# A change to a kernel

A Trainium2 kernel in raw Bass. Each change is traced through the code before it is run; then its result is given, and at the end why.

## The inputs

The reference program's inputs, by name, type and shape:

~~~text
L0_attn_x: float32 [2, 2048, 256]
L0_attn_means: float32 [8, 256]
L0_attn_prompt_weight: float32 [16, 256]
L0_attn_x_proj_weight: float32 [64, 256]
L0_attn_dt_projs_weight: float32 [256, 32]
L0_attn_dt_projs_bias: float32 [256]
L0_attn_A_logs: float32 [256, 16]
L0_attn_Ds: float32 [256]
L0_ffn_w_gate: float32 [256, 8]
L0_ffn_w1: float32 [8, 256, 512]
L0_ffn_w3: float32 [8, 256, 512]
L0_ffn_w2: float32 [8, 512, 256]
~~~

## The kernel

This version passes the check below. Parts that the changes do not touch are left out, as marked.

~~~python
from contextlib import ExitStack
import concourse.bass as bass
from concourse import mybir
F32 = mybir.dt.float32
U32 = mybir.dt.uint32
I32 = mybir.dt.int32
ALU = mybir.AluOpType
ACT = mybir.ActivationFunctionType
AX = mybir.AxisListType.X
P = 128
BATCH, LEN, D = 2, 2048, 256
TOK = BATCH * LEN
NT = TOK // P
KC = D // P
NB = 8
NS, DTR = 16, 32
NX = DTR + 2 * NS
E, H = 8, 512
HC = H // P
ROWW = D + 1
FT = (2 * TOK) // P + E - 1
FTP = FT + 1
CH = 512
NCH = TOK // CH
CPB = LEN // CH
TPC = CH // P
DG = 32
G = D // DG
NH = 4
RING = 4
SPI = G
SCAN_STEPS = (3, 4, 6, 7)
# ... lines 33 to 42 stand in the diff
    with ExitStack() as ctx:
        def sb(name, shape, dt=F32):
            return ctx.enter_context(nc.sbuf_tensor(name, shape, dt))
        def sem(name):
            return ctx.enter_context(nc.semaphore(name))
        def dram(name, shape):
            return nc.dram_tensor(name, shape, F32, kind="Internal").ap()
        xs_d = dram("xs_d", [TOK, D + 1])
# ... lines 51 to 68 stand in the diff
        whole = spare[:, 256:320].bitcast(I32)
        posf2 = spare[:, 320:384]
        prf = spare[:, 384:448].rearrange("p (a t) -> p a t", a=2)
        idp1 = spare[:, 448:480]
# ... lines 73 to 75 left out
        row = w2x[:, :].rearrange("p (t c) -> p t c", c=ROWW)
# ... lines 77 to 80 left out
        ids = sb("ids", [P, NT], U32)
        state = sb("state", [P, G * NH])
        keep = sb("keep", [P, NCH + 1])
# ... lines 84 to 95 stand in the diff
        ye = pool[:, 2560:3072].rearrange("p (s c) -> p s c", s=2)
        flat = ring[:, :, :, :].rearrange("p a b c -> p (a b c)")
# ... lines 98 to 105 left out
        ut = [v.rearrange("p (k c) -> p k c", k=KC) for v in (pool[:, 1032:2056], flat[:, 1032:2056], flat[:, 6144:7168])]
# ... lines 107 to 115 left out
        xin = ring[:, :, :, :].rearrange("p a b c -> p (a b c)").rearrange("p (t c) -> p t c", c=D)
        tmp = bc[:, :, :, :, :].rearrange("p a b c d -> p (a b c d)")
        room = [[tmp, 0, 2 * 2 * NH * CH], [late, 0, 4096]]
        def cut(n, parts=P):
            r = room[0] if room[0][1] + n <= room[0][2] else room[1]
            a = r[1]
            r[1] += n
            assert r[1] <= r[2]
            return r[0][0:parts, a:a + n]
# ... lines 125 to 131 stand in the diff
        lgT = cut(P)
        nat = cut(D * 3 + 64)
# ... lines 134 to 159 left out
        ct = cut(NB)
# ... lines 161 to 163 left out
        jt = cut(FTP, 1)
        ge = cut(FTP * NB, 1).rearrange("p (j k) -> p j k", k=NB)
        etf = cut(FTP, 1)
# ... lines 167 to 174 left out
        mrec = nat[0:NB, 3 * D + 1:3 * D + 2]
        pnat = cut(D, NS)
        xpnat = cut(D, NX)
# ... lines 178 to 184 stand in the diff
        fa = [ps("fa0", 512), ps("fa1", 512)]
        fb = [ps("fb0", 512), ps("fb1", 512)]
        pd = fb[1]
        pt = ps("pt", 512)
        py = ps("py", 512)
        pz = py
        rows_ps = [(fa[0][:, :], fb[0][:, :]), (pb[:, 0:512], pb[:, 512:1024])]
        x_ps = [fa[1][:, 0:CH // 2], fa[1][:, CH // 2:CH]]
# ... lines 193 to 209 stand in the diff
            eng.sem_inc(S["passed"], 1)
        def unit_index(chunk, g):
            return chunk * G + g
        def expert_turn(c, s):
            scans = len([m for m in SCAN_STEPS if m <= s])
            if isinstance(c, int) and c == 0:
                return s
            return c * (SPI + TPC) + (s + scans - TPC)
# ... lines 218 to 222 left out
        def landed(turn):
            return (turn + 2) * 16
        @block.sync
        def _(sp):
# ... lines 227 to 229 left out
            with sp.Fori(1, NCH // 2) as i:
                for h in range(2):
                    sp.wait_ge(x_sem[h], 16 * i)
                    apart(sp)
                    sp.dma_start(xin[:, bass.ds(8 * i + 4 * h, TPC), :],
                                 x_v[bass.ds(2 * i + h, 1), :, :, :].rearrange("o p j d -> (o p) j d")).then_inc(x_sem[h], 16)
# ... lines 236 to 242 stand in the diff
            xn_v = xn_d[0:TOK, :].rearrange("(q j p) d -> q p j d", p=P, j=TPC)
            for q in range(NCH):
                sp.wait_ge(S[f"ln_rows{q % 2}"], TPC * (q // 2 + 1))
                sp.dma_start(xn_v[q], row[:, TPC * q:TPC * q + TPC, 0:D]).then_inc(S["xn_put"], 16)
            xs_v = xs_d.rearrange("(q j p) c -> q p j c", p=P, j=TPC)
            def load_sorted(c):
                sp.wait_ge(S[f"xs_put{c // CPB}"], 16 * NT // BATCH)
                if c >= 2:
# ... lines 251 to 262 stand in the diff
                    sp.dma_start(dd_d[D * c + P * h:D * c + P * h + P, :],
                                 prep[c % 2]["dd"][h].rearrange("p k c -> p (k c)")).then_inc(S[f"dd_put{c % 2}{h}"], 16)
            def store_bc(c):
                sp.wait_ge(S["pr_xd"], c + 1)
# ... lines 267 to 272 stand in the diff
                    apart(sp)
                    sp.wait_ge(S["du_put"], unit_index(c, g) - 1)
                apart(sp)
# ... lines 276 to 278 left out
            def load_bc(c, parity, quarters=range(P // DG)):
                for q in quarters:
                    for r in range(2):
                        n = r * NS + NH * q
                        src = bc_d[bass.ds(c, 1), n:n + NH, :].rearrange("o n c -> o (n c)").to_broadcast([DG, NH * CH])
                        sp.dma_start(bc[DG * q:DG * q + DG, parity, r, :, :] if isinstance(parity, int) else
                                     bc[DG * q:DG * q + DG, bass.ds(parity, 1), r, :, :], src).then_inc(S["bc_in"], 16)
# ... lines 286 to 315 stand in the diff
                    load_bc(0, 0, [c - 2])
                if c == 3:
                    for h in range(KC):
# ... lines 319 to 335 stand in the diff
                        load_dd(c, s)
                    if s == 3:
                        if not isinstance(c, int):
                            sp.wait_ge(S["hc_done"], G * c)
                            apart(sp)
                        sp.wait_ge(S["bc_in"], 128 * (c + 1))
# ... lines 342 to 364 stand in the diff
            po.memset(ident[:, :], 0.0).then_inc(S["pool_step"], 1)
            po.memset(fold[:, :], 0.0).then_inc(S["pool_step"], 1)
            po.memset(tri, 1.0).then_inc(S["pool_step"], 1)
            po.wait_ge(S["pool_step"], 3)
# ... lines 369 to 392 left out
            po.wait_ge(S["ln_rows1"], NT // 2)
            po.wait_ge(S["pad_ready"], 1)
            po.dma_start(out[TOK:TOK + P, :], pad).then_inc(S["added"], 16)
            po.wait_ge(S["pos_ready"], 1)
            po.wait_ge(S["ln_rows0"], NT // 2)
# ... lines 398 to 430 stand in the diff
                    apart(po)
                po.wait_ge(S["added"], landed(turn - 1))
                apart(po)
                po.indirect_dma_start(out[:, :], bass.IndirectOffsetOnAxis(ap=meta.bitcast(U32)[:, slot, 0:1], axis=0),
                                      ye[:, parity, :], None, compute_op=ALU.add).then_inc(S["added"], 16)
            def add_scan(turn, c, n):
                po.wait_ge(S["yb_done"], c + 1)
                if not isinstance(c, int):
                    apart(po)
                po.wait_ge(S["added"], landed(turn - 1))
                apart(po)
                po.indirect_dma_start(out[:, :], bass.IndirectOffsetOnAxis(ap=idb[:, n:n + 1], axis=0), yb[:, n, :], None,
                                      compute_op=ALU.add).then_inc(S["added"], 16)
# ... lines 444 to 450 stand in the diff
                    for half in range(2):
                        states = slice(NH // 2 * half, NH // 2 * (half + 1))
                        c_rows = bc[:, 0, 1, states, :].rearrange("p n c -> p (n c)") if isinstance(c, int) else \
# ... lines 454 to 461 stand in the diff
            with po.Fori(1, NCH) as c:
# ... lines 463 to 470 stand in the diff
            po.wait_ge(S["added"], landed(REST_TURN + len(REST_ADDS) - 1))
        @block.scalar
        def _(ac):
            for group, name in ((((mnat, means_in), (pnat, prompt_in), (xpnat, xproj_in),
                                  (dtnat, dtw_in.rearrange("(k p) r -> p k r", p=P)),
# ... lines 476 to 482 stand in the diff
                for dst, src in group:
                    ac.dma_start(dst, src).then_inc(S[name], 16)
            ac.wait_ge(S["const_in"], 16 * CONST_LOADS)
            ac.wait_ge(S["norm_sq"], 1)
# ... lines 487 to 516 left out
            ac.wait_ge(S["const2_in"], 16 * CONST2_LOADS)
            ac.activation(aneg[:, :], aneg[:, :], ACT.Exp).then_inc(S["aneg_exp"], 1)
            def take_u(c):
                ac.wait_ge(S["pr_tr"], c + 1)
# ... lines 521 to 526 stand in the diff
                xd = prep[c % 2]["xd"]
                ac.wait_ge(S["pr_x"], c + 1)
                if c >= 2:
                    ac.wait_ge(S[f"bc_put{c % 2}"], 32 * (c // 2))
                    for h in range(KC):
                        ac.wait_ge(S[f"pr_dp{h}"], c - 1)
                ac.copy(xd, x_ps[c % 2]).then_inc(S["pr_xd"], 1)
# ... lines 534 to 549 left out
            def exps(c, g):
# ... lines 551 to 558 left out
                for n in range(NH):
                    ins = ac.activation(ring[:, g % RING, n, :], dd[:, g % 2, 0, :], ACT.Exp,
                                        scale=aneg[:, NH * g + n:NH * g + n + 1])
# ... lines 562 to 574 left out
            def hand_over(c):
# ... lines 576 to 579 left out
                ac.copy(yb[:, :, :].rearrange("p t c -> p (t c)"), ya[:, :, :].rearrange("p t c -> p (t c)")).then_inc(S["yb_done"], 1)
            def take_sum(c, g):
                u = unit_index(c, g)
                ac.wait_ge(S["sum_done"], u + 1)
# ... lines 584 to 602 stand in the diff
                ac.copy(xt[:, parity, :], bank[:, 0:D]).then_inc(S["xt_done"], 1)
            def tanh(j, parity):
                ac.wait_ge(S["a_done"], j + 1)
                ac.activation(sg[:, parity, :], fa[parity][:, :], ACT.Tanh, scale=0.5).then_inc(S["tanh_done"], 1)
# ... lines 607 to 665 left out
        def _(ve):
            chained = [0]
            def link(ins, base=0):
                chained[0] += 1
                ins.then_inc(S["chain"], 1)
# ... lines 671 to 677 stand in the diff
            link(ve.memset(keep[:, :], 1.0))
            ve.memset(keep[:, CPB:CPB + 1], 0.0).then_inc(S["dve_const"], 1)
            ve.wait_ge(S["const_in"], 16 * CONST_LOADS)
            ve.tensor_tensor_reduce(mjunk, mnat, mnat, 1.0, 0.0, ALU.mult, ALU.add, msum).then_inc(S["norm_sq"], 1)
# ... lines 682 to 687 left out
            with ve.Fori(0, NCH // 2) as i:
                base = i * LN_LINKS
                q8 = 2 * TPC * i
                for h in range(2):
                    ve.wait_ge(x_sem[h], 16 * (i + 1))
                    for t in range(TPC * h, TPC * h + TPC):
                        ins = ve.bn_stats(stats[:, t, :], xin[:, bass.ds(q8 + t, 1), :].rearrange("p o d -> p (o d)"))
                link(ins, base)
                apart(ve)
                for t in range(2 * TPC):
                    ins = ve.bn_aggr(mv[:, t, :], stats[:, t, :])
# ... lines 699 to 710 left out
                for t in range(TPC):
                    ve.tensor_scalar(row[:, bass.ds(q8 + t, 1), 0:D].rearrange("p o d -> p (o d)"),
                                     xin[:, bass.ds(q8 + t, 1), :].rearrange("p o d -> p (o d)"),
                                     mv[:, t, 0:1], rs[:, t:t + 1], ALU.subtract, ALU.mult).then_inc(S["ln_rows0"], 1)
            assert chained[0] - before_ln == LN_LINKS
# ... lines 716 to 734 stand in the diff
            def over_t(v):
                return v.rearrange("p (o k) -> p o k", o=1).to_broadcast([P, NT, NB])
# ... lines 737 to 754 left out
            half = NT * NB
# ... lines 756 to 795 left out
            for a, onehot in enumerate((o1, o2)):
                link(ve.tensor_tensor(eq, adr[:, 1, :, :], onehot, ALU.mult))
                link(ve.tensor_reduce(posf2[:, NT * a:NT * a + NT], eq, AX, ALU.add))
            link(ve.tensor_copy(whole, posf2))
            link(ve.tensor_scalar(whole, whole, P.bit_length() - 1, None, ALU.arith_shift_right))
# ... lines 801 to 811 stand in the diff
                link(ve.tensor_reduce(one, lo2, AX, ALU.add))
                link(ve.tensor_tensor(per_chunk[:, :].rearrange("p (b c) -> p b c", b=BATCH),
                                      one.rearrange("p (b o) -> p b o", o=1).to_broadcast([NB, BATCH, CPB]),
                                      c512.rearrange("p (b c) -> p b c", b=BATCH), ALU.subtract))
            def cluster_rows(c):
                if c >= 2:
                    ve.wait_ge(S["pr_x"], c - 1)
                if c:
                    ve.wait_ge(S["pr_os"], c)
# ... lines 821 to 842 stand in the diff
                ve.wait_ge(S["inv_step"], NGRP)
                link(ve.tensor_scalar(tab[:, :, 1], inv[:, 0, :], 0.0, padid, ALU.is_equal, ALU.mult))
                link(ve.scalar_tensor_tensor(tab.bitcast(U32)[:, :, 0], inv[:, 0, :], -1.0, tab[:, :, 1], ALU.add, ALU.add))
                ve.tensor_copy(tab[:, :, 1], inv[:, 1, :]).then_inc(S["tab_ready"], 1)
# ... lines 847 to 849 left out
            def prepare(c):
# ... lines 851 to 853 left out
                for h in range(KC):
                    ve.wait_ge(S["pr_ab"], KC * c + h + 1)
                    if c >= 2:
                        ve.wait_ge(S[f"dd_put{c % 2}{h}"], 16 * (c // 2))
                    ve.tensor_scalar(buf["dd"][h][:, 0, :], delta_ps[h][:, :], dtb[:, h:h + 1], 0.0, ALU.add,
# ... lines 859 to 867 stand in the diff
                    ve.wait_ge(S["pr_ln"], n + 1)
                    ve.wait_ge(S["pr_re"], n + 1)
                    ve.tensor_tensor(delta, delta, buf["el"][h], ALU.add).then_inc(S["pr_de"], 1)
# ... lines 871 to 873 left out
            def unit(c, g, parity):
                u = unit_index(c, g)
                ve.wait_ge(S["du_put"], u + 1)
                for half2 in range(2):
# ... lines 878 to 887 left out
                    for m in range(2):
                        n = 2 * half2 + m
                        r = ring[:, g % RING, n, :]
                        ve.tensor_tensor_scan(r, r, pb[:, CH * m:CH * m + CH], state[:, NH * g + n:NH * g + n + 1],
                                              ALU.mult, ALU.add).then_inc(S["scan_done"], 1)
                ve.wait_ge(S["scan_done"], 4 * u + 4)
                go_on = keep[:, c + 1:c + 2] if isinstance(c, int) else keep[:, bass.ds(c + 1, 1)]
# ... lines 895 to 907 stand in the diff
                s = sg[:, parity, :]
                ve.scalar_tensor_tensor(s, s, 1.0, fa[parity][:, :], ALU.add, ALU.mult).then_inc(S["s1_done"], 1)
                ve.wait_ge(S["s1_done"], j + 1)
                ve.wait_ge(S["b_done"], j + 1)
                ve.scalar_tensor_tensor(s, s, 0.5, fb[0][:, :], ALU.mult, ALU.mult).then_inc(S["silu_done"], 1)
# ... lines 913 to 924 left out
        def _(pe):
# ... lines 926 to 928 left out
            for k in range(KC):
# ... lines 930 to 934 left out
                for at in (0, NX):
                    ins = pe.matmul(pt[at:at + DTR, 192 + P * k:192 + P * k + P], dtnat[:, k, :], ident[:, :], start=True,
# ... lines 937 to 939 left out
            for k in range(KC):
                ins = pe.matmul(py[0:NB, 0:NS], mT[:, k, :], pT[:, k, :], start=(k == 0), stop=(k == KC - 1))
            ins.then_inc(S["ln_mm"], 2)
            pe.wait_ge(S["cp_ready"], 1)
            def turn_tokens(q):
# ... lines 945 to 947 left out
                for t in range(TPC):
                    pe.wait_ge(S[f"ln_rows{h}"], TPC * (q // 2) + t + 1)
                    for k, dst in enumerate((fa[h], fb[h])):
                        ins = pe.transpose(dst[:, P * t:P * t + P], row[:, TPC * q + t, P * k:P * k + P], ident[:, :])
# ... lines 952 to 975 left out
            def turn_rows(c):
                pe.wait_ge(S[f"xs_in{c % 2}"], 16 * (c // 2 + 1))
                if c == 0:
                    pe.wait_ge(S["ln_ev"], 2 * NCH)
                elif c == 1:
                    pe.wait_ge(S["ffn_pos_ready"], 1)
                else:
                    pe.wait_ge(S["pr_ut"], KC * (c - 1))
                for t in range(TPC):
                    for k in range(KC):
                        ins = pe.transpose(rows_ps[c % 2][k][:, P * t:P * t + P], prep[c % 2]["xsr"][:, t, P * k:P * k + P],
                                           ident[:, :])
                ins.then_inc(S["pr_tr"], 1)
            def project(c):
# ... lines 990 to 995 left out
                for k in range(KC + 1):
                    lhs, rhs = (xprojT[:, k, :], ut[c % 3][:, k, :]) if k < KC else (cpT[:, :], buf["osort"])
                    for to, tokens in halves:
                        ins = pe.matmul(x_ps[c % 2][to, :], lhs, rhs[:, tokens], start=(k == 0), stop=(k == KC),
                                        tile_position=(0, to.start))
                ins.then_inc(S["pr_x"], 1)
            def project_delta(c):
                pe.wait_ge(S["pr_xd"], c + 1)
                for turn, done in ((0, "pr_dh"), (1, "pr_dp")):
                    for h in range(KC):
                        n = (h + turn) % 2
                        at = NX * n
# ... lines 1008 to 1011 left out
                        pe.matmul(delta_ps[h][:, CH // 2 * n:CH // 2 * n + CH // 2], dtwT[at:at + DTR, P * h:P * h + P],
                                  prep[c % 2]["xd"][at:at + DTR, :], start=True, stop=True,
# ... lines 1014 to 1026 stand in the diff
                pe.wait_ge(S["y1_done"], u + 1)
                if not (isinstance(c, int) and c == 0 and g == 0):
                    pe.wait_ge(S["ya_done"], u)
# ... lines 1030 to 1055 stand in the diff
                return pe.value_load(etab[0:1, bass.ds(j, 1)], min_val=0, max_val=E - 1)
            def up(j, parity, e):
                pe.wait_ge(S["xt_done"], j + 1)
                for w, dst, done in ((w1, fa[parity], S["a_done"]), (w3, fb[0], S["b_done"])):
                    if w is w3 and not (isinstance(j, int) and j == 0):
                        pe.wait_ge(S["silu_done"], j)
                    for k in range(KC):
                        ins = pe.matmul(dst[:, :], xt[:, parity, P * k:P * k + P],
                                        w[:, bass.ds(e * (KC * H) + H * k, H)], start=(k == 0), stop=(k == KC - 1))
                    ins.then_inc(done, 1)
            def turn_h(j, parity):
                pe.wait_ge(S["silu_done"], j + 1)
                for k in range(HC):
                    ins = pe.transpose(pt[:, P * k:P * k + P], sg[:, parity, P * k:P * k + P], ident[:, :])
                ins.then_inc(S["htr_done"], 1)
            def down(j, e):
                pe.wait_ge(S["ht_done"], j + 1)
                for k in range(HC):
                    ins = pe.matmul(py[:, 0:D], ht[:, P * k:P * k + P],
                                    w2[:, bass.ds(e * (HC * D) + D * k, D)], start=(k == 0), stop=(k == HC - 1))
                ins.then_inc(S["w2_done"], 1)
            pe.wait_ge(S["pr_de"], KC * NCH)
# ... lines 1078 to 1086 stand in the diff
                elif not (isinstance(c, int) and c == 0):
                    turn_y(c - 1, k + G - 3)
                if k >= 2:
# ... lines 1090 to 1093 left out
            def units_read(c, k):
                first = isinstance(c, int) and c == 0
# ... lines 1096 to 1099 left out
            def turn(c):
                e_down, e_up = expert_of(SPI * c), expert_of(SPI * c + 1)
                for s in range(SPI):
                    j = SPI * c + 1 + s
                    up(j, (s + 1) % 2, e_up)
                    e_next = expert_of(j + 1) if s + 1 < SPI else None
                    turn_h(j - 1, s % 2)
# ... lines 1107 to 1113 stand in the diff
                    down(j - 1, e_down)
                    e_down, e_up = e_up, e_next
# ... lines 1116 to 1119 left out
            for j in REST:
# ... lines 1121 to 1126 left out
                if j + 1 < FT:
                    after_scan = j - REST[0] >= 3
                    if after_scan:
# ... lines 1130 to 1136 stand in the diff
                e_down, e_up = e_up, e_next
            pe.wait_ge(S["ht_done"], FT - 1)
            turn_h(FT - 1, (FT - 1) % 2)
            pe.wait_ge(S["ye_done"], FT)
# ... lines 1141 to 1155 left out
    for i, (shape, dtype) in enumerate(_OUTS):
# ... lines 1157 to 1162 left out
~~~

## The check

Each version is built for the chip and then run in the instruction-level simulator with its race detector on. The run must end, and the outputs must be finite and agree with the reference within bounds. A version can fail by a data race, a semaphore race, a deadlock, NaN or inf, wrong values, a read of memory that it has not written, or a refusal by the build. The simulator fills memory that was never written with NaN and refuses most reads of bytes that still belong to an earlier tile.

## Change 1, to the kernel above

~~~diff
--- before.py
+++ after.py
@@ -33,10 +33,10 @@
 REST_SCAN_STEPS = (1, 2, 3, 4)
 assert len(SCAN_STEPS) == TPC and SCAN_STEPS[-1] == SPI - 1
 REST = range(SPI * NCH + 1, FT)
-CONST_LOADS, CONST2_LOADS = 5, 7
+CONST_LOADS, CONST2_LOADS = 5, 6 + G
 GRP = 8
 NGRP = 2 * NT // GRP
-HELD = E // 2
+HOT = 3
 EPS_LN, EPS_NORM = 1e-5, 1e-12
 BIG = 3.0e38
 def program(nc, x_in, means_in, prompt_in, xproj_in, dtw_in, dtb_in, alog_in, ds_in, gate_in, w1_in, w3_in, w2_in, out):
@@ -51,18 +51,17 @@
         xn_d = dram("xn_d", [TOK + P, D])
         bc_d = dram("bc_d", [NCH, 2 * NS, CH])
         dd_d = dram("dd_d", [NCH * D, 2 * CH])
+        u_d = dram("u_d", [NCH * D, CH])
         ring = sb("ring", [P, RING, NH, CH])
         bc = sb("bc", [P, 2, 2, NH, CH])
         late = sb("late", [P, 2 * 2 * CH + 2 * TPC * D])
         dd = late[:, 0:2048].rearrange("p (s r c) -> p s r c", s=2, r=2)
         w1 = sb("w1", [P, E * KC * H])
         w3 = sb("w3", [P, E * KC * H])
-        held = w1[:, HELD * KC * H:E * KC * H]
-        oh_b = [w3[:, g * GRP * 2 * FTP:(g + 1) * GRP * 2 * FTP].rearrange("p (t a j) -> p t a j", t=GRP, a=2)
-                for g in range(NGRP - 1)] + [held[:, 0:GRP * 2 * FTP].rearrange("p (t a j) -> p t a j", t=GRP, a=2)]
-        oh_a = [held[:, (h + 2) * GRP * P - P * GRP // 2:(h + 3) * GRP * P - P * GRP // 2].rearrange("p (t j) -> p t j", t=GRP)
-                for h in range(2)]
-        spare = held[:, 3584:4096]
+        oh_b = [w3[:, h * GRP * 2 * FTP:(h + 1) * GRP * 2 * FTP].rearrange("p (t a j) -> p t a j", t=GRP, a=2)
+                for h in range(HOT)]
+        oh_a = [w3[:, 3456 + h * GRP * P:3456 + (h + 1) * GRP * P].rearrange("p (t j) -> p t j", t=GRP) for h in range(HOT)]
+        spare = w3[:, 6528:7040]
         iota128 = spare[:, 0:P]
         low = spare[:, 128:192]
         high = spare[:, 192:256]
@@ -84,12 +83,14 @@
         aneg = sb("aneg", [P, G * NH])
         ident = sb("ident", [P, P])
         fold = sb("fold", [P, DG])
+        skip = sb("skip", [DG, D])
         y1 = sb("y1", [P, P])
         meta = sb("meta", [P, SPI, 2])
         tab = sb("tab", [P, FTP, 2])
         etab = sb("etab", [1, FTP], I32)
         pool = sb("pool", [P, 5128])
-        xr = pool[:, 0:512].rearrange("p (s c) -> p s c", s=2)
+        xr = [pool[:, at:at + D] for at in (0, 256, 3072, 3328)]
+        ug = pool[0:DG, 3584:4608].rearrange("p (s c) -> p s c", s=2)
         xt = pool[:, 512:1024].rearrange("p (s c) -> p s c", s=2)
         sg = pool[:, 1024:2048].rearrange("p (s c) -> p s c", s=2)
         ht = pool[:, 2048:2560]
@@ -125,7 +126,7 @@
         xnT = cut(2 * KC * CH).rearrange("p (s k c) -> p s k c", s=2, k=KC)
         lg = cut(NT * 16).rearrange("p (t c) -> p t c", c=16)
         pad = cut(D)
-        dsb = cut(D)
+        dcol = cut(G, DG)
         ones = cut(2 * NB * NT)
         tri = cut(P)
         wg = cut(KC * DG).rearrange("p (k c) -> p k c", k=KC)
@@ -178,7 +179,6 @@
         dtnat = cut(KC * DTR).rearrange("p (k r) -> p k r", k=KC)
         mT = cut(KC * NB).rearrange("p (k r) -> p k r", k=KC)
         pT = cut(KC * NS).rearrange("p (k r) -> p k r", k=KC)
-        skip = pool[:, 5128 - TPC * D:5128].rearrange("p (t c) -> p t c", c=D)
         def ps(name, cols):
             return ctx.enter_context(nc.psum_tensor(name, [P, cols], F32))
         pb = ps("pb", 1024)
@@ -193,17 +193,18 @@
         inv = py[:, 0:2 * FTP].rearrange("p (a j) -> p a j", a=2)
         delta_ps = [fb[1], pt]
         names = """passed x_in0 x_in1 const_in const2_in pad_ready xn_put w13_in w2_in ln_stats ln_var ln_sd ln_rows0 ln_rows1
-        ln_tr ln_ev ln_mm ln_lgt ln_back acc_ready acc_put pool_const dve_const small_tr small_cp cp_ready norm_sq
+        ln_tr ln_ev ln_mm ln_lgt ln_back skip_ready acc_put pool_const dve_const small_tr small_cp cp_ready norm_sq
         norm_sqrt norm_ready sqrt_v sqrt_done chain masks_ready ranks_ready gap_ready exp_gap probs_ready pos_ready
-        ffn_pos_ready pool_step xs_put0 xs_put1 oh_a_done oh_e_done oh_i_done oh_b_done inv_step tab_ready aneg_exp xs_in0 xs_in1 pr_tr pr_ut pr_os pr_x
+        ffn_pos_ready pool_step xs_put0 xs_put1 oh_a_done oh_e_done oh_b_done oh_p_done inv_step tab_ready aneg_exp xs_in0 xs_in1 pr_tr pr_ut pr_os pr_x
         pr_xd pr_dp0 pr_dp1 pr_dh0 pr_dh1 pr_ab pr_ex pr_ln pr_de pr_du bc_put0 bc_put1 dd_put00 dd_put01 dd_put10
-        dd_put11 pr_ids pr_re bc_in dd_in0 dd_in1 exp_done du_put dbu_done scan_done h_ready hc_done sum_done y1_done
-        ytr_done ya_done yb_done idb_done meta_in0 meta_in1 xr_in0 xr_in1 xtr_done xt_done a_done b_done tanh_done s1_done silu_done
+        dd_put11 u_put0 u_put1 u_put2 ug_in0 ug_in1 pr_ids pr_re bc_in dd_in0 dd_in1 exp_done du_put dbu_done scan_done h_ready hc_done sum_done y1_done
+        ytr_done ya_done yb_done idb_done meta_in0 meta_in1 xr_in0 xr_in1 xr_in2 xr_in3 xtr_done xt_done a_done b_done tanh_done s1_done silu_done
         htr_done ht_done w2_done ye_done added""".split()
         S = {n: sem(n) for n in names}
         x_sem = [S["x_in0"], S["x_in1"]]
         dd_in = [S["dd_in0"], S["dd_in1"]]
-        xr_in = [S["xr_in0"], S["xr_in1"]]
+        xr_in = [S[f"xr_in{k}"] for k in range(4)]
+        ug_in = [S["ug_in0"], S["ug_in1"]]
         meta_in = [S["meta_in0"], S["meta_in1"]]
         block = ctx.enter_context(nc.Block())
         def apart(eng):
@@ -236,7 +237,11 @@
             def load_up(e, w, src):
                 sp.dma_start(w[:, e * KC * H:(e + 1) * KC * H].rearrange("p (k h) -> p k h", k=KC),
                              src[e].rearrange("(k p) h -> p k h", p=P)).then_inc(S["w13_in"], 16)
-            for e in range(HELD):
+            acc_v = out[0:TOK, :].rearrange("(q j p) d -> q p j d", p=P, j=TPC)
+            for q in range(NCH):
+                sp.wait_ge(x_sem[q % 2], 16 * (q // 2 + 1))
+                sp.dma_start(acc_v[q], xin[:, TPC * q:TPC * q + TPC, :]).then_inc(S["acc_put"], 16)
+            for e in range(E):
                 load_up(e, w1, w1_in)
             sp.wait_ge(S["pad_ready"], 1)
             sp.dma_start(xn_d[TOK:TOK + P, :], pad).then_inc(S["xn_put"], 16)
@@ -251,12 +256,9 @@
                     sp.wait_ge(S["pr_tr"], c - 1)
                     sp.wait_ge(S["pr_ids"], c - 1)
                 sp.dma_start(prep[c % 2]["xsr"], xs_v[c]).then_inc(S[f"xs_in{c % 2}"], 16)
-            acc_v = out[0:TOK, :].rearrange("(q j p) d -> q p j d", p=P, j=TPC)
-            for q in range(NCH):
-                if q == NCH // 2:
-                    load_sorted(0)
-                sp.wait_ge(S["acc_ready"], q + 2)
-                sp.dma_start(acc_v[q], xin[:, TPC * q:TPC * q + TPC, :]).then_inc(S["acc_put"], 16)
+            def store_u(c):
+                sp.wait_ge(S["pr_ut"], KC * (c + 1))
+                sp.dma_start(u_d[D * c:D * c + D, :].rearrange("(k p) t -> p k t", p=P), ut[c % 3]).then_inc(S[f"u_put{c % 3}"], 16)
             def store_dd(c):
                 for h in range(KC):
                     sp.wait_ge(S["pr_du"], KC * c + h + 1)
@@ -267,6 +269,11 @@
                 for n in range(2):
                     sp.dma_start(bc_d[c][:, CH // 2 * n:CH // 2 * n + CH // 2],
                                  prep[c % 2]["xd"][NX * n + DTR:NX * n + NX, :]).then_inc(S[f"bc_put{c % 2}"], 16)
+            def load_u(c, g):
+                if not (isinstance(c, int) and c == 0 and g < 2):
+                    sp.wait_ge(S["sum_done"], unit_index(c, g) - 1)
+                    apart(sp)
+                sp.dma_start(ug[:, g % 2, :], u_d[bass.ds(unit_index(c, g) * DG, DG), :]).then_inc(ug_in[g % 2], 16)
             def load_dd(c, g):
                 if not (isinstance(c, int) and c == 0 and g < 2):
                     sp.wait_ge(S["exp_done"], unit_index(c, g) - 1)
@@ -286,30 +293,35 @@
             def load_down(e):
                 sp.dma_start(w2[:, e * HC * D:(e + 1) * HC * D].rearrange("p (k d) -> p k d", k=HC),
                              w2_in[e].rearrange("(k p) d -> p k d", p=P)).then_inc(S["w2_in"], 16)
+            load_sorted(0)
             sp.wait_ge(S["acc_put"], 16 * NCH)
+            sp.wait_ge(S["ln_rows0"], NT // 2)
+            sp.wait_ge(S["ln_rows1"], NT // 2)
             load_sorted(1)
             def load_meta(j, slot, parity):
                 sp.dma_start(meta[:, slot, :], tab[:, bass.ds(j, 1), :].rearrange("p o c -> p (o c)")).then_inc(meta_in[parity], 16)
             load_sorted(2)
+            store_u(0)
             store_bc(0)
             for c in range(NCH):
                 if c + 3 < NCH:
                     load_sorted(c + 3)
                 if c + 1 < NCH:
+                    store_u(c + 1)
                     store_bc(c + 1)
                 store_dd(c)
                 if c == 0:
                     for h in range(2):
                         sp.wait_ge(S[f"xs_put{h}"], 16 * NT // BATCH)
                     sp.wait_ge(S["xn_put"], 16 * (NCH + 1))
-                if c < NCH // 2:
-                    for e in (2 * c, 2 * c + 1):
-                        load_down(e)
-                else:
-                    if c == NCH // 2:
-                        sp.wait_ge(S["inv_step"], NGRP)
-                    for e in (2 * c - NCH, 2 * c - NCH + 1):
-                        load_up(e, w3, w3_in)
+                    sp.wait_ge(S["inv_step"], NGRP)
+                    sp.wait_ge(S["tab_ready"], 1)
+                    for j in range(5):
+                        if j >= 2:
+                            sp.wait_ge(meta_in[j % 2], 16 * (j // 2))
+                        load_meta(j, j, j % 2)
+                load_down(c)
+                load_up(c, w3, w3_in)
                 if c == 2:
                     sp.wait_ge(S["bc_put0"], 32)
                 if 2 <= c < 2 + P // DG:
@@ -319,17 +331,14 @@
                         sp.wait_ge(S[f"dd_put0{h}"], 16)
                     load_dd(0, 0)
                     load_dd(0, 1)
-            sp.wait_ge(S["tab_ready"], 1)
-            for e in range(HELD, E):
-                load_up(e, w1, w1_in)
-            for j in range(4):
-                if j >= 2:
-                    sp.wait_ge(meta_in[j % 2], 16)
-                load_meta(j, j, j % 2)
             for n in range(KC * 2):
                 sp.wait_ge(S[f"dd_put{n // 2}{n % 2}"], 16 * NCH // 2)
             for n in range(2):
                 sp.wait_ge(S[f"bc_put{n}"], 32 * NCH // 2)
+            for n in range(3):
+                sp.wait_ge(S[f"u_put{n}"], 16 * ((NCH - 1 - n) // 3 + 1))
+            load_u(0, 0)
+            load_u(0, 1)
             def turn(c):
                 for s in range(SPI):
                     if not (isinstance(c, int) and s < 2):
@@ -342,23 +351,25 @@
                         if not isinstance(c, int):
                             apart(sp)
                     j = SPI * c + 1 + s
-                    sp.wait_ge(S["xtr_done"], j + 1)
+                    sp.wait_ge(S["xtr_done"], j + 2)
                     if not isinstance(c, int):
                         apart(sp)
-                    sp.wait_ge(meta_in[s % 2], 16 * (SPI // 2 * c + (s + 2) // 2 + 1))
+                    sp.wait_ge(meta_in[(s + 1) % 2], 16 * (SPI // 2 * c + (s + 3) // 2 + 1))
                     if not isinstance(c, int):
                         apart(sp)
-                    load_meta(j + 3, (s + 4) % SPI, s % 2)
+                    load_meta(j + 4, (s + 5) % SPI, (s + 1) % 2)
+                    if not (isinstance(c, int) and s < 2):
+                        load_u(c, s)
                     if 3 <= s < 3 + P // DG:
                         load_bc((c + 1) % NCH, (c + 1) % 2, [s - 3])
             turn(0)
             with sp.Fori(1, NCH) as c:
                 turn(c)
             for j in REST:
-                if j + 3 < FT:
-                    sp.wait_ge(S["xtr_done"], j + 1)
-                    sp.wait_ge(meta_in[(j + 3) % 2], 16 * ((j + 1) // 2 + 1))
-                    load_meta(j + 3, (j + 3) % SPI, (j + 3) % 2)
+                if j + 4 < FT:
+                    sp.wait_ge(S["xtr_done"], j + 2)
+                    sp.wait_ge(meta_in[j % 2], 16 * ((j + 2) // 2 + 1))
+                    load_meta(j + 4, (j + 4) % SPI, j % 2)
             sp.wait_ge(S["bc_in"], 128 * (NCH + 1))
         @block.gpsimd
         def _(po):
@@ -398,33 +409,26 @@
             po.wait_ge(S["pool_const"], 3)
             for t in range(NT):
                 scatter(xs_d, pos_a, t, S[f"xs_put{t // (NT // BATCH)}"])
-            po.wait_ge(S["ffn_pos_ready"], 1)
-            po.wait_ge(S["pool_const"], 10)
-            for g in range(NGRP):
-                shape, at = [P, GRP, FTP], GRP * g % NT
-                po.wait_ge(S["oh_e_done"], g + 1)
-                po.tensor_tensor(oh_b[g][:, :, 0, :], oh_b[g][:, :, 1, :],
-                                 idp1[:, at:at + GRP].rearrange("p (t o) -> p t o", o=1).to_broadcast(shape),
-                                 ALU.mult).then_inc(S["oh_i_done"], 1)
-                po.wait_ge(S["oh_i_done"], g + 1)
-                po.tensor_tensor(oh_b[g][:, :, 1, :], oh_b[g][:, :, 1, :],
-                                 prf[:, g * GRP // NT, at:at + GRP].rearrange("p (t o) -> p t o", o=1).to_broadcast(shape),
-                                 ALU.mult).then_inc(S["oh_b_done"], 1)
-            def gather(j, slot, parity):
-                po.wait_ge(meta_in[parity], 16 * (j // 2 + 1) if isinstance(j, int) else 8 * j + (16 if parity == 0 else 8))
-                if not isinstance(j, int):
+            def gather(j, slot):
+                fixed = isinstance(j, int)
+                po.wait_ge(meta_in[slot % 2], 16 * (j // 2 + 1) if fixed else 8 * j + (16 if slot % 2 == 0 else 8))
+                if not fixed:
                     apart(po)
-                if not isinstance(j, int) or j >= 2:
-                    po.wait_ge(S["xtr_done"], j - 1)
-                if not isinstance(j, int):
+                if not fixed or j >= 4:
+                    po.wait_ge(S["xtr_done"], j - 3)
+                if not fixed:
                     apart(po)
-                po.indirect_dma_start(xr[:, parity, :], None, xn_d[:, :],
-                                      bass.IndirectOffsetOnAxis(ap=meta.bitcast(U32)[:, slot, 0:1], axis=0)).then_inc(xr_in[parity], 16)
+                po.indirect_dma_start(xr[slot % 4], None, xn_d[:, :],
+                                      bass.IndirectOffsetOnAxis(ap=meta.bitcast(U32)[:, slot, 0:1], axis=0)).then_inc(xr_in[slot % 4], 16)
             po.wait_ge(S["xn_put"], 16 * (NCH + 1))
             po.wait_ge(S["pr_tr"], NCH - 1)
             po.wait_ge(S["pr_ids"], NCH - 1)
-            for j in range(3):
-                gather(j, j, j % 2)
+            gather(0, 0)
+            gather(1, 1)
+            for h in range(KC):
+                po.wait_ge(S[f"dd_put0{h}"], 16 * NCH // 2)
+            gather(2, 2)
+            gather(3, 3)
             def add_expert(turn, j, slot, parity):
                 po.wait_ge(S["ye_done"], j + 2)
                 if not isinstance(j, int):
@@ -444,7 +448,9 @@
             po.wait_ge(S["acc_put"], 16 * NCH)
             def turn(c):
                 for s in range(SPI):
-                    gather(SPI * c + 3 + s, (s + 3) % SPI, (s + 1) % 2)
+                    gather(SPI * c + 4 + s, (s + 4) % SPI)
+                    if s in SCAN_STEPS and not isinstance(c, int):
+                        add_scan(expert_turn(c, s) - 1, c - 1, SCAN_STEPS.index(s))
                     po.wait_ge(S["h_ready"], unit_index(c, s) + 1)
                     if not isinstance(c, int):
                         apart(po)
@@ -454,8 +460,6 @@
                             bc[:, bass.ds(c % 2, 1), 1, states, :].rearrange("p o n c -> p (o n c)")
                         r = ring[:, s % RING, states, :].rearrange("p n c -> p (n c)")
                         ins = po.tensor_tensor(r, r, c_rows, ALU.mult)
-                        if half == 0 and s in SCAN_STEPS and not isinstance(c, int):
-                            add_scan(expert_turn(c, s) - 1, c - 1, SCAN_STEPS.index(s))
                     ins.then_inc(S["hc_done"], 1)
                     add_expert(expert_turn(c, s), SPI * c + s, s, s % 2)
             turn(0)
@@ -463,8 +467,8 @@
                 turn(c)
             for i, (kind, n) in enumerate(REST_ADDS):
                 if kind == "expert":
-                    if n + 3 < FT:
-                        gather(n + 3, (n + 3) % SPI, (n + 3) % 2)
+                    if n + 4 < FT:
+                        gather(n + 4, (n + 4) % SPI)
                     add_expert(REST_TURN + i, n, n % SPI, n % 2)
                 else:
                     add_scan(REST_TURN + i, NCH - 1, n)
@@ -476,7 +480,7 @@
                                   (wg[:, :, NB:2 * NB], gate_in.rearrange("(k p) e -> p k e", p=P))), "const_in"),
                                 ((*((dtb[:, k:k + 1], dtb_in[P * k:P * k + P].rearrange("(p o) -> p o", o=1))
                                     for k in range(KC)),
-                                  (dsb, ds_in.rearrange("(o d) -> o d", o=1).to_broadcast([P, D])),
+                                  *((dcol[:, g:g + 1], ds_in[DG * g:DG * g + DG].rearrange("(p o) -> p o", o=1)) for g in range(G)),
                                   *((aneg[DG * q:DG * q + DG, :].rearrange("p (g n) -> p g n", g=G),
                                      alog_in.rearrange("(g d) (q n) -> q d g n", d=DG, n=NH)[q])
                                     for q in range(P // DG))), "const2_in")):
@@ -521,6 +525,7 @@
                 if c >= 3:
                     ac.wait_ge(S["pr_x"], c - 2)
                     ac.wait_ge(S["pr_du"], KC * (c - 2))
+                    ac.wait_ge(S[f"u_put{c % 3}"], 16 * (c // 3))
                 for k in range(KC):
                     ac.copy(ut[c % 3][:, k, :], rows_ps[c % 2][k]).then_inc(S["pr_ut"], 1)
             def take_x(c):
@@ -584,19 +589,27 @@
                 if not (isinstance(c, int) and c == 0 and g == 0):
                     ac.wait_ge(S["ytr_done"], u)
                 ac.copy(y1[:, :], pz[:, 256:384]).then_inc(S["y1_done"], 1)
+            def weigh(g):
+                ac.wait_ge(S["oh_b_done"], g + 1)
+                for t in range(GRP):
+                    at = GRP * g + t
+                    ins = ac.activation(oh_b[g % HOT][:, t, 1, :], oh_b[g % HOT][:, t, 1, :], ACT.Copy,
+                                        scale=prf[:, at // NT, at % NT:at % NT + 1])
+                ins.then_inc(S["oh_p_done"], 1)
+            for g in range(NGRP - 2):
+                weigh(g)
             take_u(0)
+            weigh(NGRP - 2)
             take_x(0)
+            weigh(NGRP - 1)
             for c in range(NCH):
-                if 0 < c and c + 1 < NCH:
+                if c + 1 < NCH:
                     take_u(c + 1)
                 softplus_abs(c)
                 softplus_exp(c)
-                if 0 < c and c + 1 < NCH:
+                if c + 1 < NCH:
                     take_x(c + 1)
                 softplus_ln(c)
-                if c == 0:
-                    take_u(1)
-                    take_x(1)
             ac.wait_ge(S["aneg_exp"], 2)
             def evac_xt(j, parity, bank=pt):
                 ac.wait_ge(S["xtr_done"], j + 1)
@@ -671,7 +684,6 @@
                 ve.wait_ge(S["chain"], base + chained[0])
             ve.memset(wg[:, :, 2 * NB:DG], 0.0)
             ve.memset(pad, 0.0).then_inc(S["pad_ready"], 1)
-            ve.sem_inc(S["acc_ready"], 1)
             ve.memset(ones, 1.0)
             ve.memset(state[:, :], 0.0)
             ve.memset(cpT[:, :], 0.0)
@@ -716,19 +728,11 @@
             chained[0] = before_ln + LN_LINKS * (NCH // 2)
             ve.wait_ge(S["ln_rows0"], NT // 2)
             ve.engine_nop().then_inc(S["sqrt_v"], 1)
-            def start_sums(first, end):
-                before = chained[0]
-                with ve.Fori(first, end) as q:
-                    x_q = xin[:, bass.ds(TPC * q, TPC), :]
-                    ve.wait_ge(S["acc_ready"], q + 1)
-                    link(ve.tensor_tensor(skip, row[:, bass.ds(TPC * q, TPC), 0:D],
-                                          dsb.rearrange("p (o d) -> p o d", o=1).to_broadcast([P, TPC, D]), ALU.mult),
-                         q - first if first else q)
-                    ve.tensor_tensor(x_q, x_q, skip, ALU.add).then_inc(S["acc_ready"], 1)
-                chained[0] = before + end - first
             ve.wait_ge(S["const2_in"], 16 * CONST2_LOADS)
-            ve.wait_ge(S["ln_rows1"], NT // 4)
-            start_sums(0, NCH // 2)
+            ve.wait_ge(S["pool_const"], 1)
+            ve.tensor_tensor(skip[:, :].rearrange("p (g d) -> p g d", g=G),
+                             ident[0:DG, 0:DG].rearrange("p (o d) -> p o d", o=1).to_broadcast([DG, G, DG]),
+                             dcol.rearrange("p (g o) -> p g o", o=1).to_broadcast([DG, G, DG]), ALU.mult).then_inc(S["skip_ready"], 1)
             ve.wait_ge(S["ln_rows1"], NT // 2)
             def over_k(v):
                 return v.rearrange("p (t o) -> p t o", o=1).to_broadcast([P, NT, NB])
@@ -801,11 +805,6 @@
             link(ve.tensor_copy(high, whole))
             link(ve.scalar_tensor_tensor(low, high, -float(P), posf2, ALU.mult, ALU.add))
             ve.engine_nop().then_inc(S["ffn_pos_ready"], 1)
-            last = NB - 1
-            link(ve.tensor_tensor(ge[:, :, 0:last], jt.rearrange("p (j o) -> p j o", o=1).to_broadcast([1, FTP, last]),
-                                  ct[0:1, 0:last].rearrange("p (o k) -> p o k", o=1).to_broadcast([1, FTP, last]), ALU.is_ge))
-            link(ve.tensor_reduce(etf, ge[:, :, 0:last], AX, ALU.add))
-            link(ve.tensor_copy(etab[:, :], etf))
             diag = ident[0:NB, 0:NB].rearrange("p (o k) -> p o k", o=1).to_broadcast([NB, BATCH, NB])
             for src, at, one, per_chunk in ((ex, 0, lo1, lo_c), (cs, NT // BATCH - 1, hi1, hi_c)):
                 link(ve.tensor_tensor(lo2, src[0:NB, 0:half].rearrange("p (b k i) -> p b k i", **by_i)[:, :, :, at], diag, ALU.mult))
@@ -821,22 +820,22 @@
                 osort = prep[c % 2]["osort"]
                 link(ve.tensor_scalar(over, iota512[:, :], hi_c[:, c:c + 1], None, ALU.is_ge))
                 ve.scalar_tensor_tensor(osort, iota512[:, :], lo_c[:, c:c + 1], over, ALU.is_ge, ALU.subtract).then_inc(S["pr_os"], 1)
-            cluster_rows(0)
-            cluster_rows(1)
-            start_sums(NCH // 2, NCH)
-            ve.wait_ge(S["acc_ready"], NCH + 1)
             ve.wait_ge(S["aneg_exp"], 1)
             ve.tensor_scalar(aneg[:, :], aneg[:, :], -1.0, None, ALU.mult).then_inc(S["aneg_exp"], 1)
-            def tile_hot(g):
+            def one_hots(g):
+                at = GRP * g % NT
                 shape = [P, GRP, FTP]
-                ve.tensor_tensor(oh_b[g][:, :, 1, :], iota128[:, 0:FTP].rearrange("p (o j) -> p o j", o=1).to_broadcast(shape),
+                if g >= HOT:
+                    ve.wait_ge(S["inv_step"], g - HOT + 1)
+                ve.tensor_tensor(oh_b[g % HOT][:, :, 1, :], iota128[:, 0:FTP].rearrange("p (o j) -> p o j", o=1).to_broadcast(shape),
                                  high[:, GRP * g:GRP * g + GRP].rearrange("p (t o) -> p t o", o=1).to_broadcast(shape),
                                  ALU.is_equal).then_inc(S["oh_e_done"], 1)
-            def row_hot(g):
+                ve.wait_ge(S["oh_e_done"], g + 1)
+                ve.tensor_tensor(oh_b[g % HOT][:, :, 0, :], oh_b[g % HOT][:, :, 1, :],
+                                 idp1[:, at:at + GRP].rearrange("p (t o) -> p t o", o=1).to_broadcast(shape),
+                                 ALU.mult).then_inc(S["oh_b_done"], 1)
                 shape = [P, GRP, P]
-                if g >= 2:
-                    ve.wait_ge(S["inv_step"], g - 1)
-                ve.tensor_tensor(oh_a[g % 2], iota128.rearrange("p (o j) -> p o j", o=1).to_broadcast(shape),
+                ve.tensor_tensor(oh_a[g % HOT], iota128.rearrange("p (o j) -> p o j", o=1).to_broadcast(shape),
                                  low[:, GRP * g:GRP * g + GRP].rearrange("p (t o) -> p t o", o=1).to_broadcast(shape),
                                  ALU.is_equal).then_inc(S["oh_a_done"], 1)
             def slot_table():
@@ -859,9 +858,6 @@
                                      ALU.max).then_inc(S["pr_re"], 1)
                 if c + 2 < NCH:
                     cluster_rows(c + 2)
-                if 2 <= c <= NGRP // 2:
-                    row_hot(2 * c - 2)
-                    row_hot(2 * c - 1)
                 for h in range(KC):
                     n = KC * c + h
                     delta, du = buf["dd"][h][:, 0, :], buf["dd"][h][:, 1, :]
@@ -895,13 +891,18 @@
                 ve.tensor_scalar(state[:, NH * g:NH * g + NH], ring[:, g % RING, :, CH - 1], go_on, None,
                                  ALU.mult).then_inc(S["h_ready"], 1)
             for g in range(NGRP):
-                tile_hot(g)
-            for g in range(2):
-                row_hot(g)
+                one_hots(g)
+                if g in (4, 6):
+                    cluster_rows(g // 2 - 2)
+            last = NB - 1
+            link(ve.tensor_tensor(ge[:, :, 0:last], jt.rearrange("p (j o) -> p j o", o=1).to_broadcast([1, FTP, last]),
+                                  ct[0:1, 0:last].rearrange("p (o k) -> p o k", o=1).to_broadcast([1, FTP, last]), ALU.is_ge))
+            link(ve.tensor_reduce(etf, ge[:, :, 0:last], AX, ALU.add))
+            link(ve.tensor_copy(etab[:, :], etf))
             take_ids(0)
             for c in range(NCH):
                 prepare(c)
-                if c == NCH - 3:
+                if c == 0:
                     slot_table()
             def silu(j, parity):
                 ve.wait_ge(S["tanh_done"], j + 1)
@@ -1014,13 +1015,17 @@
                                   tile_position=(at, 0)).then_inc(S[f"{done}{h}"], 1)
             def fold_states(c, g):
                 u = unit_index(c, g)
+                pe.wait_ge(ug_in[g % 2], 16 * (c * (G // 2) + g // 2 + 1))
                 pe.wait_ge(S["hc_done"], u + 1)
                 if not (isinstance(c, int) and c == 0 and g == 0):
                     pe.wait_ge(S["y1_done"], u)
                 for n in range(NH):
                     for q in range(TPC):
-                        ins = pe.matmul(pz[DG * q:DG * q + DG, 256:384], fold[:, :], ring[:, g % RING, n, P * q:P * q + P],
-                                        start=(n == 0), stop=(n == NH - 1), tile_position=(0, DG * q))
+                        pe.matmul(pz[DG * q:DG * q + DG, 256:384], fold[:, :], ring[:, g % RING, n, P * q:P * q + P],
+                                  start=(n == 0), stop=False, tile_position=(0, DG * q))
+                for q in range(TPC):
+                    ins = pe.matmul(pz[DG * q:DG * q + DG, 256:384], skip[:, DG * g:DG * g + DG], ug[:, g % 2, P * q:P * q + P],
+                                    start=False, stop=True, tile_position=(0, DG * q))
                 ins.then_inc(S["sum_done"], 1)
             def turn_y(c, g):
                 u = unit_index(c, g)
@@ -1030,26 +1035,26 @@
                 pe.transpose(pz[:, 384:512], y1[:, :], ident[:, :]).then_inc(S["ytr_done"], 1)
             def invert(g):
                 pe.wait_ge(S["oh_a_done"], g + 1)
-                pe.wait_ge(S["oh_b_done"], g + 1)
+                pe.wait_ge(S["oh_p_done"], g + 1)
                 for t in range(GRP):
-                    ins = pe.matmul(py[:, 0:2 * FTP], oh_a[g % 2][:, t, :], oh_b[g][:, t, :, :].rearrange("p a j -> p (a j)"),
+                    ins = pe.matmul(py[:, 0:2 * FTP], oh_a[g % HOT][:, t, :], oh_b[g % HOT][:, t, :, :].rearrange("p a j -> p (a j)"),
                                     start=(g == 0 and t == 0), stop=(g == NGRP - 1 and t == GRP - 1))
                 ins.then_inc(S["inv_step"], 1)
+            for g in range(NGRP - 2):
+                invert(g)
             turn_rows(0)
+            invert(NGRP - 2)
             for c in range(NCH):
                 project(c)
-                if 0 < c < NCH - 1:
+                if c == 0:
+                    invert(NGRP - 1)
+                if c < NCH - 1:
                     turn_rows(c + 1)
                 project_delta(c)
-                if c == 0:
-                    turn_rows(1)
-                if 0 < c <= NGRP // 2:
-                    invert(2 * c - 2)
-                    invert(2 * c - 1)
-            def turn_x(j, parity, landed, bank=pt):
-                pe.wait_ge(xr_in[parity], landed)
+            def turn_x(slot, landed, bank=pt):
+                pe.wait_ge(xr_in[slot], landed)
                 for k in range(KC):
-                    ins = pe.transpose(bank[:, P * k:P * k + P], xr[:, parity, P * k:P * k + P], ident[:, :])
+                    ins = pe.transpose(bank[:, P * k:P * k + P], xr[slot][:, P * k:P * k + P], ident[:, :])
                 ins.then_inc(S["xtr_done"], 1)
             def expert_of(j):
                 apart(pe)
@@ -1078,9 +1083,10 @@
             pe.wait_ge(S["pr_xd"], NCH)
             pe.wait_ge(S["w13_in"], 16 * 2 * E)
             pe.wait_ge(S["tab_ready"], 1)
-            turn_x(0, 0, 16)
+            pe.wait_ge(S["skip_ready"], 1)
+            turn_x(0, 16)
             up(0, 0, expert_of(0))
-            turn_x(1, 1, 16)
+            turn_x(1, 16)
             def fold_units(c, k):
                 if k >= 3:
                     turn_y(c, k - 3)
@@ -1107,7 +1113,7 @@
                     pe.wait_ge(S["ye_done"], j)
                     fold_units(c, s)
                     pe.wait_ge(S["ht_done"], j)
-                    turn_x(j + 1, s % 2, 16 * (SPI // 2 * c + (s + 2) // 2 + 1))
+                    turn_x((s + 2) % 4, 16 * (SPI // 4 * c + (s + 2) // 4 + 1))
                     units_read(c, s)
                     if isinstance(c, int) and s == 0:
                         pe.wait_ge(S["w2_in"], 16 * E)
@@ -1130,7 +1136,7 @@
                         pe.wait_ge(S["ya_done"], G * NCH)
                     else:
                         pe.wait_ge(S["ht_done"], j)
-                    turn_x(j + 1, (j + 1) % 2, 16 * ((j + 1) // 2 + 1), pd if after_scan else pt)
+                    turn_x((j + 1) % 4, 16 * ((j + 1) // 4 + 1), pd if after_scan else pt)
                 if j - REST[0] < 3:
                     units_read(NCH, j - REST[0])
                 down(j - 1, e_down)
~~~

### Trace

1. Hunks in order.
- Constants: `CONST2_LOADS` = 6 + G = 14; `HELD` is replaced by `HOT = 3`.
- Storage: new `u_d`; `oh_b`, `oh_a` and `spare` all in w3; new `skip`; four `xr` slots and `ug` in `pool`; `dcol` for `dsb`.
- Semaphores: u_put0..2, ug_in0..1, xr_in2..3, oh_p_done, skip_ready come; acc_ready and oh_i_done go.
- SP: acc_v stores x directly, all of w1 loads early, `store_u`, `load_u`, meta five deep, w3 loads from c = 0.
- Pool: its one-hot products are removed; gathers run four deep; `add_scan` is moved.
- ACT: `weigh`, a u_put wait in `take_u`, a new order at c = 0.
- DVE: `skip` product, `one_hots`, early `slot_table`, later `etab`.
- PE: `fold_states` gains the skip matmuls; `invert` runs early; `turn_x` uses four slots.

2. Sizes. FT = 64 + 7 = 71 and FTP = 72. One `oh_b` is 8·2·72 = 1152 columns, three end at 3456. Three `oh_a` of 1024 end at 6528, where spare starts and runs to 7040 of 8192. No overlap. The const2 loads are 2 dtb + 8 dcol + 4 aneg = 14, which agrees.

3. Can a w3 load overwrite a one-hot? The first `load_up(0, w3, w3_in)` follows `sp.wait_ge(S["inv_step"], NGRP)` and the `tab_ready` wait. inv_step at 8 means every invert finished, so the last readers of `oh_a`, `oh_b`, `prf` and `idp1` are done.

4. One-hot ring. `one_hots(3)` waits inv_step 1, the release of slot 0; g = 7 waits 5, the release of group 4 in slot 1. `weigh(g)` waits oh_b_done g+1, which follows DVE's read of the a = 1 plane. `invert` waits oh_p_done and oh_a_done. The removed Pool wait `pool_const, 10` covered `idp1`; DVE now reads it. DVE's own wait for the iotas is in unprinted lines, so this stays open at low weight.

5. Start-up cycle? PE: invert 0..5, turn_rows(0), invert(6), project(0), invert(7), turn_rows(1), project_delta(0). ACT: weigh 0..5, take_u(0), weigh(6), take_x(0), weigh(7), take_u(1). DVE: one_hots 0..7 with cluster_rows at 4 and 6. one_hots(7) needs only inv_step 5; project(0) needs pr_os 1 from g = 4. `take_x(1)` needs project(1), which follows project_delta(0), the pattern c > 0 already uses. slot_table waits for inv_step 8, due from invert(7). No cycle shows.

6. Meta counts. Five loads give parity 0: j = 0, 2, 4 and parity 1: j = 1, 3. Turn s = 0 waits meta_in[1] at 16·(0+1+1) = 32, right for two loads; s = 1 waits meta_in[0] at 48, right for three. Initially j = 4 waits 32 before issue, so the gather of j = 2 waiting at 32 is not met by load 4. Slot (j+4)%8 held j-4. xtr_done j+2 follows `pe.wait_ge(S["ye_done"], j)`, and tile j-1 reusing ye needs the add of j-3, so the earlier add is over.

7. xr slots. The gather of j waits xtr_done j-3, that is turn_x(j-4) done. PE's next tile is j+1 = 8c+s+2, slot (s+2)%4, count 2c+(s+2)//4+1. At c = 1, s = 0: tile 10, slot 2, third use (2, 6, 10), 16·3. It agrees. Gathers 2 and 3 write pool 3072:3584 only after both dd_put0 sems reach 64.

8. ug. Unit u waits ug_in at 16·(4c+g//2+1); the reload waits sum_done u-1, which is fold u-2 complete. Row start 32·(8c+g) matches D·c + 32g. The skip product has K = 32 on partitions 0..31, output on quadrant q at tile (0, 32q), start=False after that quadrant's own start=True. It accumulates diag(Ds)·u correctly. Moving operand, weights and PSUM target are legal.

9. acc. x goes to out before the adds; Pool waits acc_put 128. xin is overwritten by load_sorted(1) only after acc_put and both ln_rows waits. Closed by those SP lines.

10. Who still reads `ut` now? `store_u(c)` adds a DMA reader: `ut[c % 3]` → u_d, incrementing u_put{c%3}. Waits on u_put are in two places. `take_u(c)` waits 16·(c//3): c = 3 waits u_put0 16, c = 6 waits u_put0 32 (stores 0 and 3), c = 7 waits u_put1 32 (stores 1 and 4). After that, only SP waits for stores 5, 6 and 7, before load_u(0,0).

11. What else owns those bytes? ut[0] is pool 1032:2056; `sg` is pool 1024:2048. ut[1] is flat 1032:2056, inside ring slot 0 (flat 0:2048); ut[2] is flat 6144:7168, inside ring slot 3. The first sg writer is `tanh(0)` on ACT, after a_done 1. `up(0)` on PE needs pr_de 16, pr_xd 8, w13_in 256, tab_ready, skip_ready, xr_in[0] and xt_done. Gather 0 needs xn_put, pr_tr 7, pr_ids 7 and meta. None is a u_put wait.

12. Could an indirect path order store 6 before tanh(0)? pr_de comes from DVE and ACT arithmetic. w13_in comes from loads issued on SP after store_u(6), but the Trainium skill's DMA page says completion is not FIFO per issuing engine and two DMAs on one engine or queue are not ordered; so w13_in or dd_put proves nothing about u_put. SP's final u_put wait releases only load_u and later loads, while tanh(0) needs none of them.

13. The same for ring slot 0: `exps(0, 0)` writes ring[:, 0, n, :] over flat 1032:2056, where store 7 reads ut[1]. Lines 551 to 558 are left out, but the diff leaves them unchanged and the u_put names are new, so they cannot wait on it. The dd inputs of units 0 and 1 are issued before SP's last waits. Nothing orders the write after the read. In time store_u(7) goes out long before, so values would probably be right; the order is still missing.

14. `cut`: dsb's 256 columns become 8, so the later cuts that stay in bc move down by 248. By the printed cuts only `nat`, at 3656:4488, crosses the end of bc's first half at 4096; the cuts left out come after it.

15. Weighing. Counts, PSUM and rings hold. The fault found is a data race: the DMA stores of ut for chunks 6 and 7 against ACT's writes of sg and ring slot 0, with u_put awaited by SP alone. Less certain are the shifted cuts and DVE's wait for idp1. The forecast is a race report; a detector that treats one queue as ordered would let the version pass.

Verdict before the run: it fails with a data race (chance of passing: 36 in 100).

### Result

The version passed the check. It also gave the right result on a Trainium2 chip.

## Why change 1 passed

A near version failed with a data race:

~~~text
RaceCondition: Single-core race (core 0)
READ(bc) without proper synchronization with prior op WRITE(bc) that updates const2_in to 48, but this READ only waited on const2_in >= 0. The prior op is SDMA packets on HWDGE queue of Activation (qActDynamicHW) engines 0,1,2,3,4,5,6,7,8,9,10,11,12,13,14,15 (#7 on engine 0).
Prior Instruction I-1500 : ACT DMACopy out=[dt.float32@bc_set+2816:[[8192, 32], [1, 1]]] in=[dt.float32@in_L0_attn_Ds_dram_set:[[1, 32], [1, 1]]] queue=qActDynamicHW mode=Copy oob_is_err=True cce_op=AluOpType.bypass single_packet=False ant_dge_precooked=True  update:S[const2_in]+=16
[cut]
~~~

From that version to this one (the hunks that bear on the fault; 2 others are left out):

~~~diff
--- before.py
+++ after.py
@@ -729,4 +729,6 @@
             ve.wait_ge(S["ln_rows0"], NT // 2)
             ve.engine_nop().then_inc(S["sqrt_v"], 1)
+            ve.wait_ge(S["const2_in"], 16 * CONST2_LOADS)
+            ve.wait_ge(S["pool_const"], 1)
             ve.tensor_tensor(skip[:, :].rearrange("p (g d) -> p g d", g=G),
                              ident[0:DG, 0:DG].rearrange("p (o d) -> p o d", o=1).to_broadcast([DG, G, DG]),
~~~

The change adds a DVE product on `skip` that reads `dcol`, which is filled by eight small DMAs queued from ACT. `ve.wait_ge(S["const2_in"], 16 * CONST2_LOADS)` keeps it right: 2 dtb, 8 dcol and 4 aneg loads make 14, so DVE waits for 224.

The near version lacked that line and the `pool_const` wait. Its message names a WRITE(bc) that brings const2_in to 48, against a READ that waited for 0. The third load of the group is `dcol[:, 0:1]`, 32 partitions by one element from the Ds input, which fits I-1500. The cuts before `dcol` take 2048 + 512 + 256 = 2816 columns of bc, the offset in the message. The reader's instruction is cut; the `skip` product is the only printed read of `dcol`, and the added wait stands directly before it. `ve.wait_ge(S["pool_const"], 1)` likewise likely orders the read of `ident`; no message shows that.

The old reader of Ds stood behind the same const2_in wait.

The `ut` stores hold for `sg` as well. `tanh(0)` follows `up(0)`, which follows w13_in 256. `load_up(7, w3, w3_in)` is queued on SP after `store_u(6)` and `store_u(7)`, and all have 128 partitions, so all 16 engines. The DMA page says a later descriptor's completion guarantees that an earlier one in that queue has finished reading.

The trace in hindsight. Step 12 went wrong, and step 13 built on it. It took "not FIFO per issuing engine" to mean that `w13_in` "proves nothing about u_put". The hazard is a store's read of `ut` before a later overwrite, and the same DMA page guarantees the earlier read. The loads' full count on 16 engines therefore covers the read sides of stores 6 and 7. That closes `sg` from printed lines. For ring slot 0, step 13 inferred a missing order from the new name u_put alone. It never asked whether ACT's program order puts `evac_xt(0)`, which waits `xtr_done` behind the PE's w13_in wait, ahead of `exps(0, 0)`. That order is not printed, so it supported no claim of a race. Two smaller slips changed no conclusion. Step 11 put ut[1] inside ring slot 0, but flat 1032:2056 runs 8 columns into slot 1. Step 6 read ye_done j as tile j-1, but `add_expert` waits j + 2 for tile j, so ye_done j vouches only for tile j-2, whose reuse of ye needs the add of j-4; that is still the add that the meta slot needs.

No step asked who writes `dcol` before the `skip` product. Step 2 counted 14 loads but never tied the count to DVE's wait; the printed line does.

To carry over. When a change adds an SBUF read of DMA-loaded constants, find the reader engine's own wait for the full load count, or its wait on a signal sent behind another engine's such wait. When a buffer is overwritten after a store has read it, a later load's full count on the same queue and engines covers that read.
